# A change to a kernel

A Trainium2 kernel in raw Bass. Each change is traced through the code before it is run; then its result is given, and at the end why.

## The inputs

From the reference program:

~~~python
kernel_name = 'mk_adj_resnorm_d1_adj_r2_7bb461'
_drawn_inputs = setup_inputs
def setup_inputs(seed: int=0):
    np.random.seed(seed)
    _w = jnp.asarray
    def _rec_inputs():
        import jax
        import jax.numpy as jnp
        _gk = jax.random.key(seed)
        x = 7.22e-05 + 1 * jax.random.normal(jax.random.fold_in(_gk, 1), (16, 512, 512), jnp.float32)
        _w = (1.0 + jnp.arange(512, dtype=jnp.float32)) ** (-0.5)
        _w = _w / _w.mean()
        _pij = jnp.clip(0.0078125 * _w[:, None] * _w[None, :], 0.0, 1.0)
        _a = jax.random.uniform(jax.random.fold_in(_gk, 2), (512, 512)) < _pij
        _a = jnp.logical_or(_a, jnp.eye(512, dtype=bool))
        _af = _a.astype(jnp.float32)
        adj = _af
        return (x, adj)
    x, adj = _rec_inputs()
    def _L0_gnn_setup():
        import jax, jax.numpy as jnp
        import numpy as np
        EPS = 1e-08
        def _row_stochastic_causal(A, causal_mask):
            A = A * causal_mask
            deg = jnp.maximum(A.sum(axis=-1, keepdims=True), EPS)
            return A / deg
        key = jax.random.key(seed)
        k = jax.random.split(key, 5)
        B, N, D = (4, 1024, 512)
        s = 1.0 / np.sqrt(D)
        h = jax.random.normal(k[0], (B, N, D), dtype=jnp.float32)
        W_lang = jax.random.normal(k[1], (D, D), dtype=jnp.float32) * s
        W_grav = jax.random.normal(k[2], (D, D), dtype=jnp.float32) * s
        W_V = jax.random.normal(k[3], (D, D), dtype=jnp.float32) * s
        W_O = jax.random.normal(k[4], (D, D), dtype=jnp.float32) * s
        causal_mask = jnp.tril(jnp.ones((N, N), dtype=jnp.float32))
        gate_logit = jnp.zeros((), jnp.float32)
        log_sigma = jnp.zeros((), jnp.float32)
        return {'h': h, 'causal_mask': causal_mask, 'W_lang': W_lang, 'W_grav': W_grav, 'W_V': W_V, 'W_O': W_O, 'gate_logit': gate_logit, 'log_sigma': log_sigma}
    _L0_gnn_all = _L0_gnn_setup()
    _L0_gnn_in = {k: v for k, v in _L0_gnn_all.items() if k in ('W_lang', 'W_grav', 'W_V', 'W_O', 'gate_logit', 'log_sigma')}
    del _L0_gnn_all
    return {'x': x, 'adj': adj, 'L0_gnn_W_lang': _L0_gnn_in['W_lang'], 'L0_gnn_W_grav': _L0_gnn_in['W_grav'], 'L0_gnn_W_V': _L0_gnn_in['W_V'], 'L0_gnn_W_O': _L0_gnn_in['W_O'], 'L0_gnn_gate_logit': _L0_gnn_in['gate_logit'], 'L0_gnn_log_sigma': _L0_gnn_in['log_sigma']}
def setup_inputs(seed=0):
    import zlib
    import numpy as np
    out = dict(_drawn_inputs(seed))
    spreads = {}
    factors = {}
    for name, (base, spread) in spreads.items():
        noise = np.random.default_rng([zlib.crc32(name.encode()), seed]).standard_normal(out[name].shape)
        drawn = base * np.exp(spread * noise) if base else spread * noise
        out[name] = jnp.asarray(drawn.astype(out[name].dtype))
    for name, factor in factors.items():
        out[name] = (out[name] * factor).astype(out[name].dtype)
    return out
~~~

## The kernel

This version passes the check below. Parts that the changes do not touch are left out, as marked.

~~~python
from contextlib import ExitStack
import concourse.bass as bass
from concourse import mybir
ALU = mybir.AluOpType
ACT = mybir.ActivationFunctionType
F32 = mybir.dt.float32
F32R = mybir.dt.float32r
P = 128
EPS_DEG = 1e-8
EPS_NORM = 1e-8
EPS_LN = 1e-5
RING = 4
Q = 32
WARM_UP = 10
G_BLOCKS = [(0, 1, 2), (1, 2, 3), (2, 3), (0, 3)]
OFF_BLOCKS = [(i, j) for i in range(4) for j in G_BLOCKS[i] if j != i]
START = [(kind, k) for k in range(4) for kind in ("xT", "wgT")] + [("wlT", k) for k in range(4)]
PROLOGUE = ([("zg", k) for k in range(4)] + [("zl", k) for k in range(3)] + [("wvo", k) for k in range(4)]
            + [("zl", 3)] + [("u", k) for k in range(4)])
BATCH = ([("zg", 1, 0), ("hsq", 0, 0), ("zg", 1, 1), ("zg", 1, 2), ("zg", 1, 3), ("r", 0, 0), ("zl", 1, 0),
          ("zl", 1, 1), ("zl", 1, 2), ("zl", 1, 3), ("u", 1, 0), ("u", 1, 1), ("u", 1, 2), ("u", 1, 3)]
         + [("out", 0, i) for i in range(4)])
LAST = (BATCH[:10]
# ... lines 24 to 26 left out
SPLIT = ("zg", "zl", "u", "kT")
def splits(tiles):
    return [t for t in tiles if t[0] in SPLIT]
class Stream:
    def __init__(self, names, tiles, split, first):
        self.place = {t: n for n, t in enumerate(names)}
        self.place_split = {t: n for n, t in enumerate(splits(names))}
        self.tiles, self.split, self.first = tiles, split, first
    def number(self, name):
        return self.tiles + self.place[name]
    def upto(self, name):
        return self.tiles + (self.place[name] + 1)
    def split_upto(self, name):
        return self.split + (self.place_split[name] + 1)
    def bank(self, name):
        return (self.first + self.place[name]) % RING
def graph_attention(nc, x, adj, w_lang, w_grav, w_v, w_o, gate_logit, log_sigma, out):
    B, N, D = x.shape
    T = N // P
    QN = P // Q
# ... lines 47 to 53 left out
    def natural(w):
        return w.rearrange("(t p) d -> p t d", p=P)
    with ExitStack() as ctx:
        def sb(name, shape, dt=F32):
            return ctx.enter_context(nc.sbuf_tensor(name, shape, dt))
        def sem(name):
            return ctx.enter_context(nc.semaphore(name))
        def hi_lo(name):
            return sb(name + "_hi", [P, T, D], F32R), sb(name + "_lo", [P, T, D], F32R)
# ... lines 63 to 69 left out
        al = sb("al", [P, T, N])
# ... lines 71 to 84 left out
        sum_l = sb("sum_l", [P, T])
        deg = sb("deg", [P, 5, T])
        scale_g = sb("scale_g", [P, T])
        scale_l = sb("scale_l", [P, T])
        bn = sb("bn", [P, T, 6])
        mv = sb("mv", [P, T, 2])
# ... lines 91 to 95 left out
        gate_exp, sigma, gate_1p = scal[:, 2:3], scal[:, 3:4], scal[:, 4:5]
        w_l, w_g, sigma2, inv_sigma2 = scal[:, 5:6], scal[:, 6:7], scal[:, 7:8], scal[:, 8:9]
        wg_nat, wl_nat, wo_blocks, wv_nat, wv, woT = al, ag, mask_r, xb, u[1], kT
        y_last = xb
        g_bank = [ctx.enter_context(nc.psum_tensor(f"g_bank{i}", [P, N], F32)) for i in range(T)]
        ring = [ctx.enter_context(nc.psum_tensor(f"ring{i}", [P, N], F32)) for i in range(RING)]
# ... lines 102 to 113 left out
        stream_ready, hi_written, evacuated = sem("stream_ready"), sem("hi_written"), sem("evacuated")
        gg_rows, gg_diag, gg_off, gg_full = sem("gg_rows"), sem("gg_diag"), sem("gg_off"), sem("gg_full")
        gg_copied, gl_copied = sem("gg_copied"), sem("gl_copied")
        gl_rows, gl_diag, gl_off, gl_full = sem("gl_rows"), sem("gl_diag"), sem("gl_off"), sem("gl_full")
# ... lines 118 to 120 left out
        exp_arg, exp_done, ag_masked, ag_scaled = sem("exp_arg"), sem("exp_done"), sem("ag_masked"), sem("ag_scaled")
        al_masked, k_ready = sem("al_masked"), sem("k_ready")
        deg_step = sem("deg_step")
        DEG_G, DEG_ALL = 3, 7
        bn_written, moments, var_ready, rstd_ready, y_done = (
            sem("bn_written"), sem("moments"), sem("var_ready"), sem("rstd_ready"), sem("y_done"))
        k_blocks = sem("k_blocks")
        kT_hi_written = sem("kT_hi_written")
        kT_split = sem("kT_split")
        off_stored = sem("off_stored")
        off_loaded = sem("off_loaded")
        k_turned = nc.dram_tensor("k_turned", [T, P, N], F32).ap()
        k_by_part = k_turned.rearrange("t (b j) (d r) -> t d j b r", j=Q, d=QN)
        k_stored = [sem(f"k_stored{i}") for i in range(T)]
        k_loaded = [sem(f"k_loaded{i}") for i in range(T)]
        off_turned = nc.dram_tensor("off_turned", [2, P, len(OFF_BLOCKS) * P], F32).ap()
        off_by_part = off_turned.rearrange("g (b j) (d r) -> g d j b r", j=Q, d=QN)
        off_wide = off[:, :, :].rearrange("p s n -> p (s n)")
        block = ctx.enter_context(nc.Block())
        def all_batches(engine, batch, last_two):
            per, per_split = len(BATCH), len(splits(BATCH))
            for b in range(B - 2):
                batch(b, b % 2, Stream(BATCH, b * per + n_pro, b * per_split + n_pro, b * per % RING))
            b = B - 2
            last_two(b, Stream(LAST, b * per + n_pro, b * per_split + n_pro, 0))
        @block.sync
        def _(sp):
            def load_blocks(tile, blocks, loaded):
                for a in range(QN):
                    sp.dma_start(tile[a * Q:(a + 1) * Q, :, :].rearrange("j k (c i) -> j k c i", i=Q),
                                 blocks[a]).then_inc(loaded, 16)
            def store_rows(b, rows=y):
                for i in range(T):
                    sp.wait_ge(y_done, b * T + (i + 1))
                    sp.dma_start(out_rows[b][i], rows[:, i, :]).then_inc(stored, 16)
            def load_residual(b):
                sp.wait_ge(stored, b * (16 * T))
                sp.dma_start(y[:, :, :], x_rows[b]).then_inc(y_loaded, 16)
            for k in range(T):
                sp.dma_start(y[:, :, k * P:(k + 1) * P], x_rows[0][:, :, k * P:(k + 1) * P])\
                    .then_inc(x0_loaded[k], 16)
            sp.dma_start(wl_nat[:, :, :], natural(w_lang)).then_inc(wl_loaded, 16)
            sp.dma_start(wv_nat[:, :, :], natural(w_v)).then_inc(wv_loaded, 16)
            load_blocks(wo_blocks, w_o_blocks, wo_loaded)
            sp.dma_start(gate_in, gate_logit.to_broadcast([P, 1])).then_inc(scalars_loaded, 16)
            sp.dma_start(sig_in, log_sigma.to_broadcast([P, 1])).then_inc(scalars_loaded, 16)
            sp.dma_start(mask[:, :, :], natural(adj)).then_inc(adj_loaded, 16)
            sp.wait_ge(wv_split, T)
            load_blocks(xb, x_blocks[1], xb_loaded)
            def turn_off(which, b, rows_done):
                g = ("g", "l").index(which)
                sp.wait_ge(rows_done, b * T + T)
                sp.dma_start(off_turned[g], off_wide).then_inc(off_stored, 16)
                sp.wait_ge(off_stored, b * 32 + (g + 1) * 16)
                for d in range(QN):
                    sp.dma_start(off_wide[d * Q:(d + 1) * Q, :].rearrange("j (b r) -> j b r", b=QN),
                                 off_by_part[g, d]).then_inc(off_loaded, 16)
            def turn_k(b):
                for i in range(T):
                    sp.wait_ge(k_blocks, b * T + (i + 1))
                    sp.dma_start(k_turned[i], ag[:, i, :]).then_inc(k_stored[i], 16)
                    if i:
                        fetch_k(b, i - 1)
                fetch_k(b, T - 1)
            def fetch_k(b, i):
                sp.wait_ge(k_stored[i], b * 16 + 16)
                for d in range(QN):
                    sp.dma_start(al[d * Q:(d + 1) * Q, i, :].rearrange("j (b r) -> j b r", b=QN),
                                 k_by_part[i, d]).then_inc(k_loaded[i], 16)
            def load_x(b):
                sp.wait_ge(whole_transposed, b * T)
                load_blocks(xb, x_blocks[b], xb_loaded)
            def batch(b, parity, stream):
                turn_off("g", b, gg_off)
                load_x(b + 2)
                turn_off("l", b, gl_off)
                if b:
                    load_residual(b)
                turn_k(b)
                store_rows(b)
            def last_two(b, stream):
                turn_off("g", b, gg_off)
                turn_off("l", b, gl_off)
                load_residual(b)
                turn_k(b)
                sp.wait_ge(whole_transposed, b * T + 2 * T)
                sp.dma_start(y_last[:, :, :], x_rows[b + 1]).then_inc(y_last_loaded, 16)
                store_rows(b)
                store_rows(b + 1, y_last)
            all_batches(sp, batch, last_two)
            sp.wait_ge(stored, 16 * T * B)
        @block.tensor
        def _(pe):
            def claim_bank(n):
                if not isinstance(n, int) or n >= RING:
                    pe.wait_ge(evacuated, n - (RING - 1))
            def transposed(bank, blocks):
                for j, blk in enumerate(blocks):
                    last = nc.tensor.transpose(bank[:, j * P:(j + 1) * P], blk, ident[:, :])
                return last
            def product_step(psum, left, right, k):
                (lh, ll), (rh, rl) = left(k), right(k)
                nc.tensor.matmul(psum, lh, rh, start=k == 0, stop=False)
                nc.tensor.matmul(psum, lh, rl, start=False, stop=False)
                return nc.tensor.matmul(psum, ll, rh, start=False, stop=k == T - 1)
            def product(psum, left, right):
                for k in range(T):
                    last = product_step(psum, left, right, k)
                return last
            def column_block(pair, i):
                return lambda k: tuple(t[:, k, i * P:(i + 1) * P] for t in pair)
            def whole_row(pair):
                return lambda k: tuple(t[:, k, :] for t in pair)
            def project(bank, kind, i):
                if kind == "zg":
                    last = product(bank[:, :], column_block(wgT, i), whole_row(xT))
                elif kind == "zl":
                    last = product(bank[:, :], column_block(wlT, i), whole_row(xT))
                else:
                    last = product(bank[:, :], column_block(xT, i), whole_row(wvo))
                last.then_inc(stream_ready, 1)
            def gram_row(z, i, rows_done):
                step = G_BLOCKS[i][1] - G_BLOCKS[i][0]
                cols = slice(G_BLOCKS[i][0], G_BLOCKS[i][-1] + 1, step)
                psum = g_bank[i][:, :].rearrange("p (c n) -> p c n", n=P)[:, cols, :]
                right = [t[:, :, :].rearrange("p k (c n) -> p k c n", n=P) for t in z]
                product(psum, column_block(z, i), lambda k: tuple(t[:, k, cols, :] for t in right))\
                    .then_inc(rows_done, 1)
            def mirror(full):
                for s, (i, j) in enumerate(OFF_BLOCKS):
                    last = nc.tensor.transpose(g_bank[j][:, i * P:(i + 1) * P], off[:, s, :], ident[:, :])
                last.then_inc(full, 1)
# ... lines 253 to 267 left out
            def start_zg_step(k):
                pe.wait_ge(start_evacuated, START.index(("wgT", k)) + 1)
                for i in range(T):
                    last = product_step(ring[i][:, :], column_block(wgT, i), whole_row(xT), k)
                    if k == T - 1:
                        last.then_inc(stream_ready, 1)
# ... lines 274 to 283 left out
            for n, (kind, i) in enumerate(PROLOGUE):
# ... lines 285 to 293 left out
                elif (kind, i) == ("u", 0):
                    pe.wait_ge(evacuated, PROLOGUE.index(("wvo", T - 1)) + 1)
                if kind == "wvo":
                    product(bank[:, :], column_block(wv, i), whole_row(woT)).then_inc(stream_ready, 1)
                else:
                    project(bank, kind, i)
            class Steps:
                def __init__(self, b, stream):
                    self.b, self.stream = b, stream
                def begin(self, name):
                    claim_bank(self.stream.number(name))
                    return ring[self.stream.bank(name)]
                def gram_g(self, db, row_tiles=range(T)):
                    for i in row_tiles:
                        gram_row(zg, i, gg_rows)
                def gram_l(self, db):
                    for i in range(T):
                        pe.wait_ge(exp_arg, (self.b + db) * T + (i + 1))
                        gram_row(zl, i, gl_rows)
                def mirror_g(self, db):
                    pe.wait_ge(gg_off, (self.b + db) * T + T)
                    mirror(gg_full)
                    self.hsq_as_rows(db)
                def hsq_as_rows(self, db):
                    pe.wait_ge(hsq_widened, (self.b + db) + 1)
                    self.column_as_rows("hsq", db, hsq_wide)
                def mirror_l(self, db):
                    pe.wait_ge(gl_off, (self.b + db) * T + T)
                    mirror(gl_full)
                def r_as_rows(self, db):
                    pe.wait_ge(r_widened, (self.b + db) + 1)
                    self.column_as_rows("r", db, r_wide)
                def column_as_rows(self, kind, db, wide):
                    bank = self.begin((kind, db, 0))
                    nc.tensor.transpose(bank[:, 0:P], wide[:, :, :].rearrange("p s t -> p (s t)"), ident[:, :])\
                        .then_inc(stream_ready, 1)
                def project(self, kind, i):
                    bank = self.begin((kind, 1, i))
                    if (kind, i) == ("zg", 0):
                        pe.wait_ge(whole_split, self.b * T + 2 * T)
                    project(bank, kind, i)
                def transpose_k(self, db, i):
                    bank = self.begin(("kT", db, i))
                    pe.wait_ge(k_ready, (self.b + db) * T + (i + 1))
                    transposed(bank, [al[:, i, j * P:(j + 1) * P] for j in range(T)]).then_inc(stream_ready, 1)
                def aggregate(self, db, i, parity, by_dma=False):
                    bank = self.begin(("out", db, i))
                    if by_dma:
                        pe.wait_ge(kT_split, self.b * T + (i + 1))
                    else:
                        pe.wait_ge(evacuated, self.stream.upto(("kT", db, i)))
                    kT_i = [t[:, i, :].rearrange("p (k n) -> p k n", n=P) for t in kT]
                    product(bank[:, :], lambda k: tuple(t[:, k, :] for t in kT_i), whole_row(u[parity]))\
                        .then_inc(stream_ready, 1)
            def batch(b, parity, stream):
                s = Steps(b, stream)
                s.gram_g(0)
                s.project("zg", 0)
                s.hsq_as_rows(0)
                s.project("zg", 1)
                s.project("zg", 2)
                s.gram_l(0)
                s.project("zg", 3)
                s.r_as_rows(0)
                for i in range(T):
                    s.project("zl", i)
                for i in range(T):
                    s.project("u", i)
                for i in range(T):
                    s.aggregate(0, i, parity, by_dma=True)
            def last_two(b, stream):
                s = Steps(b, stream)
                s.gram_g(0)
                s.project("zg", 0)
                s.hsq_as_rows(0)
                s.project("zg", 1)
                s.project("zg", 2)
                s.gram_l(0)
                s.project("zg", 3)
                s.r_as_rows(0)
                for i in range(T):
                    s.project("zl", i)
                s.project("u", 0)
                pe.wait_ge(evacuated, stream.upto(("zg", 1, T - 1)))
                pe.wait_ge(al_masked, b * T + T)
                s.gram_g(1)
                s.aggregate(0, 0, 0, by_dma=True)
                s.mirror_g(1)
                s.aggregate(0, 1, 0, by_dma=True)
                s.gram_l(1)
                s.aggregate(0, 2, 0, by_dma=True)
                s.r_as_rows(1)
                s.mirror_l(1)
                s.project("u", 1)
                s.project("u", 2)
                s.project("u", 3)
                s.transpose_k(1, 0)
                s.aggregate(0, 3, 0, by_dma=True)
                s.transpose_k(1, 1)
                pe.wait_ge(evacuated, stream.upto(("u", 1, T - 1)))
                for i in range(T):
                    s.aggregate(1, i, 1)
                    if i + 2 < T:
                        s.transpose_k(1, i + 2)
            all_batches(pe, batch, last_two)
        @block.scalar
        def _(act):
            act.wait_ge(neg_half_ready, 1)
            nc.scalar.activation(gate_1p, neg_half[:, 0:1], ACT.Exp).then_inc(table_loaded, 1)
            for k in range(T):
                act.dma_start(wg_nat[:, :, k * P:(k + 1) * P], natural(w_grav)[:, :, k * P:(k + 1) * P])\
                    .then_inc(wg_loaded[k], 16)
            def split_hi(bank, ready, pair, i):
                act.wait_ge(stream_ready, ready)
                nc.scalar.activation(pair[0][:, i, :], bank[:, :], ACT.Copy).then_inc(hi_written, 1)
            def whole_hi_part(b, k, pair):
                act.wait_ge(whole_transposed, b * T + (k + 1))
                nc.scalar.activation(pair[0][:, k, :], whole[:, k % 2, :], ACT.Copy).then_inc(whole_hi, 1)
            for n, (kind, k) in enumerate(START):
                act.wait_ge(start_ready, n + 1)
                nc.scalar.activation({"xT": xT, "wgT": wgT, "wlT": wlT}[kind][0][:, k, :], g_bank[n % T][:, :],
                                     ACT.Copy).then_inc(start_hi, 1)
            for n, (kind, i) in enumerate(PROLOGUE):
                split_hi(ring[n % RING], n + 1, {"zg": zg, "zl": zl, "wvo": wvo, "u": u[0]}[kind], i)
                if (kind, i) == ("zg", T - 1):
                    act.wait_ge(wv_loaded, 16)
                    for k in range(T):
                        nc.scalar.activation(wv[0][:, k, :], wv_nat[:, k, :], ACT.Copy).then_inc(wv_hi, 1)
                        if k:
                            whole_hi_part(0, k - 1, woT)
                    whole_hi_part(0, T - 1, woT)
                    act.wait_ge(scalars_loaded, 32)
                    nc.scalar.activation(gate_exp, gate_in, ACT.Exp, scale=-1.0).then_inc(scalar_exps, 1)
                    nc.scalar.activation(sigma, sig_in, ACT.Exp).then_inc(scalar_exps, 1)
            for k in range(T):
                whole_hi_part(1, k, xT)
            act.wait_ge(scalar_step, 5)
            class Steps:
                def __init__(self, b, stream):
                    self.b, self.stream = b, stream
                def hi(self, kind, db, i, pair):
                    name = (kind, db, i)
                    split_hi(ring[self.stream.bank(name)], self.stream.upto(name), pair, i)
                def hi_k(self, i):
                    act.wait_ge(k_loaded[i], self.b * (16 * QN) + 16 * QN)
                    nc.scalar.activation(kT[0][:, i, :].rearrange("p (k b i) -> p k b i", k=T, i=Q),
                                         al[:, i, :].rearrange("p (b k i) -> p k b i", k=T, i=Q), ACT.Copy)\
                        .then_inc(kT_hi_written, 1)
                def copy_off(self, db, diag_read, done, row_tiles=range(T)):
                    for i in row_tiles:
                        mine = [s for s, (a, _) in enumerate(OFF_BLOCKS) if a == i]
                        j0 = OFF_BLOCKS[mine[0]][1]
                        act.wait_ge(diag_read, (self.b + db) * T + (i + 1))
                        nc.scalar.activation(off[:, mine[0]:mine[-1] + 1, :],
                                             g_bank[i][:, j0 * P:(j0 + len(mine)) * P]
                                             .rearrange("p (c n) -> p c n", n=P), ACT.Copy).then_inc(done, 1)
                def copy_mirrors(self, which, done, banks):
                    act.wait_ge(off_loaded, self.b * (32 * QN) + (16 * QN) * (("g", "l").index(which) + 1))
                    mirrored = off_wide.rearrange("p (b s i) -> p s b i", b=QN, i=Q)
                    for j in banks:
                        mine = [s for s, (_, c) in enumerate(OFF_BLOCKS) if c == j]
                        i0 = OFF_BLOCKS[mine[0]][0]
                        nc.scalar.activation(
                            g_bank[j][:, i0 * P:(i0 + len(mine)) * P].rearrange("p (s b i) -> p s b i", b=QN, i=Q),
                            mirrored[:, mine[0]:mine[-1] + 1, :, :], ACT.Copy).then_inc(done, 1)
                def widen(self, db, ready, count, col, wide, done):
                    act.wait_ge(ready, count)
                    nc.scalar.activation(wide[:, :, :], col[:, :].unsqueeze(1).to_broadcast([P, P // T, T]),
                                         ACT.Copy).then_inc(done, 1)
                def widen_hsq(self, db):
                    self.widen(db, gg_diag, (self.b + db) * T + T, hsq, hsq_wide, hsq_widened)
                def widen_r(self, db):
                    self.widen(db, r_ready, (self.b + db) + 1, r, r_wide, r_widened)
                def exp(self, db, i):
                    act.wait_ge(exp_arg, (self.b + db) * T + (i + 1))
                    nc.scalar.activation(ag[:, i, :], ag[:, i, :], ACT.Exp, scale=inv_sigma2).then_inc(exp_done, 1)
                def scale_ag(self, db, row_tiles=range(T)):
                    act.wait_ge(deg_step, (self.b + db) * DEG_ALL + DEG_G)
                    for i in row_tiles:
                        nc.scalar.activation(ag[:, i, :], ag[:, i, :], ACT.Copy, scale=scale_g[:, i:i + 1])\
                            .then_inc(ag_scaled, 1)
            def until_zl(s):
                s.widen_hsq(0)
                s.hi("zg", 1, 0, zg)
                s.hi("zg", 1, 1, zg)
                s.copy_mirrors("g", gg_copied, range(T))
                s.exp(0, 0)
                s.hi("zg", 1, 2, zg)
                s.exp(0, 1)
                s.exp(0, 2)
                s.exp(0, 3)
                s.widen_r(0)
                s.scale_ag(0, range(2))
                s.hi("zg", 1, 3, zg)
                s.scale_ag(0, range(2, T))
                s.hi("zl", 1, 0, zl)
                s.copy_mirrors("l", gl_copied, range(T))
                for i in range(1, T):
                    s.hi("zl", 1, i, zl)
            def batch(b, parity, stream):
                s = Steps(b, stream)
                until_zl(s)
                for i in range(3):
                    s.hi("u", 1, i, u[1 - parity])
                s.hi_k(0)
                s.hi("u", 1, 3, u[1 - parity])
                for i in range(1, T):
                    s.hi_k(i)
                for k in range(T):
                    whole_hi_part(b + 2, k, xT)
            def last_two(b, stream):
                s = Steps(b, stream)
                until_zl(s)
                s.hi("u", 1, 0, u[1])
                s.copy_off(1, gg_diag, gg_off, range(T - 1))
                s.hi_k(0)
                s.copy_off(1, gg_diag, gg_off, [T - 1])
                s.widen_hsq(1)
                for i in range(1, T):
                    s.hi_k(i)
                for i in range(T):
                    s.exp(1, i)
                s.copy_off(1, gl_diag, gl_off)
                s.widen_r(1)
                s.scale_ag(1)
                s.hi("u", 1, 1, u[1])
                s.hi("u", 1, 2, u[1])
                s.hi("u", 1, 3, u[1])
                s.hi("kT", 1, 0, kT)
                for i in range(1, T):
                    s.hi("kT", 1, i, kT)
            all_batches(act, batch, last_two)
        @block.vector
        def _(dve):
            def split_lo(bank, hi_count, pair, i):
                dve.wait_ge(hi_written, hi_count)
                nc.vector.tensor_tensor(pair[1][:, i, :], bank[:, :], pair[0][:, i, :].bitcast(F32),
                                        ALU.subtract).then_inc(evacuated, 1)
            def whole_transpose(b, k, blocks):
                if k >= 2:
                    dve.wait_ge(whole_split, b * T + (k - 1))
                elif not isinstance(b, int) or b > 0:
                    dve.wait_ge(whole_split, (b - 1) * T + (k + 3))
                nc.vector.transpose(whole[:, k % 2, :], blocks[:, k, :]).then_inc(whole_transposed, 1)
            def whole_lo_part(b, k, pair):
                dve.wait_ge(whole_hi, b * T + (k + 1))
                nc.vector.tensor_tensor(pair[1][:, k, :], whole[:, k % 2, :], pair[0][:, k, :].bitcast(F32),
                                        ALU.subtract).then_inc(whole_split, 1)
            def x_transpose(b, k):
                if k == 0:
                    dve.wait_ge(xb_loaded, b * (16 * QN))
                whole_transpose(b, k, xb)
            for n, (kind, k) in enumerate(START):
# ... lines 547 to 550 left out
            for n, (kind, i) in enumerate(PROLOGUE):
# ... lines 552 to 555 left out
                if (kind, i) == ("zg", T - 1):
                    dve.wait_ge(wo_loaded, 16 * QN)
                    whole_transpose(0, 0, wo_blocks)
                    whole_transpose(0, 1, wo_blocks)
# ... lines 560 to 563 left out
                if (kind, i) == ("zl", 0):
                    dve.wait_ge(table_loaded, 1)
                    dve.wait_ge(scalar_exps, 2)
                    nc.vector.tensor_scalar_add(gate_1p, gate_exp, 1.0).then_inc(scalar_step, 1)
                    nc.vector.tensor_tensor(sigma2, sigma, sigma, ALU.mult).then_inc(scalar_step, 1)
                    dve.wait_ge(scalar_step, 2)
                    nc.vector.reciprocal(w_l, gate_1p).then_inc(scalar_step, 1)
                    nc.vector.reciprocal(inv_sigma2, sigma2).then_inc(scalar_step, 1)
                    dve.wait_ge(scalar_step, 4)
                    nc.vector.tensor_scalar(w_g, w_l, -1.0, 1.0, ALU.mult, ALU.add).then_inc(scalar_step, 1)
            for k in range(T):
                whole_lo_part(1, k, xT)
# ... lines 576 to 580 left out
            class Steps:
                def __init__(self, b, stream):
                    self.b, self.stream = b, stream
                def rows(self, db, i):
                    return (self.b + db) * T + (i + 1)
                def lo(self, kind, db, i, pair):
                    name = (kind, db, i)
                    split_lo(ring[self.stream.bank(name)], self.stream.split_upto(name), pair, i)
                def diagonals(self, db, rows_done, factor, col, done, row_tiles=range(T), turned=None):
                    for i in row_tiles:
                        dve.wait_ge(rows_done, self.rows(db, i))
                        nc.vector.scalar_tensor_tensor(
                            out=diag_out[:, i, :], in0=g_bank[i][:, i * P:(i + 1) * P], scalar=factor,
# ... lines 594 to 601 left out
                def repeat_row(self, kind, db):
                    bank = ring[self.stream.bank((kind, db, 0))]
                    dve.wait_ge(stream_ready, self.stream.upto((kind, db, 0)))
                    nc.vector.memset(wait_carrier[:, ("hsq", "r").index(kind)], 0.0)
                    for t in range(T):
                        last = nc.vector.stream_shuffle(row[:, t * P:(t + 1) * P], bank[:, 0:P], [t] * Q)
                    last.then_inc(evacuated, 1)
                def exponent(self, db, i, copied=False):
                    if copied:
                        dve.wait_ge(gg_copied, self.rows(db, i))
                        if i == 0:
                            dve.wait_ge(evacuated, self.stream.upto(("hsq", db, 0)))
                    nc.vector.scalar_tensor_tensor(
                        out=ag[:, i, :], in0=g_bank[i][:, :], scalar=hsq[:, i:i + 1], in1=row[:, :],
                        op0=ALU.subtract, op1=ALU.subtract).then_inc(exp_arg, 1)
                def exponents_row(self, db):
                    self.repeat_row("hsq", db)
                    self.exponents_full(db)
                def exponents_full(self, db):
                    dve.wait_ge(gg_full, 1)
                    dve.wait_ge(evacuated, self.stream.upto(("hsq", db, 0)))
                def mask_ag(self, db, i):
                    dve.wait_ge(exp_done, self.rows(db, i))
                    nc.vector.scalar_tensor_tensor(
                        out=ag[:, i, :], in0=ag[:, i, :], scalar=1.0, in1=mask[:, i, :],
                        op0=ALU.min, op1=ALU.mult, accum_out=sum_g[:, i:i + 1]).then_inc(ag_masked, 1)
                def scale_of_ag(self, db):
                    dve.wait_ge(ag_masked, self.rows(db, T - 1))
                    step = (self.b + db) * DEG_ALL
                    nc.vector.tensor_scalar_max(deg[:, 0, :], sum_g[:, :], EPS_DEG).then_inc(deg_step, 1)
                    dve.wait_ge(deg_step, step + 1)
                    nc.vector.reciprocal(deg[:, 1, :], deg[:, 0, :]).then_inc(deg_step, 1)
                    dve.wait_ge(deg_step, step + 2)
                    nc.vector.tensor_scalar_mul(scale_g[:, :], deg[:, 1, :], w_g).then_inc(deg_step, 1)
                def clamp_norms(self, db):
                    dve.wait_ge(gl_diag, self.rows(db, T - 1))
                    nc.vector.tensor_scalar_max(nsq_max[:, :], nsq[:, :], EPS_NORM * EPS_NORM)\
                        .then_inc(r_clamped, 1)
                def scale_first_mask(self, db):
                    dve.wait_ge(evacuated, self.stream.upto(("r", db, 0)))
                    nc.vector.tensor_tensor(mask_r[:, 0, :], mask[:, 0, :], row[:, :], ALU.mult)\
                        .then_inc(first_mask_r_ready, 1)
                def mask_al(self, db, i, copied=False):
                    if copied:
                        dve.wait_ge(gl_copied, self.rows(db, T - 1))
                    elif db == 0 and self.b < B - 2:
                        pass
                    elif i == 0:
                        dve.wait_ge(gl_full, 1)
                    if db == 0:
                        dve.wait_ge(mask_r_ready, self.rows(0, i))
                    elif i == 0:
                        dve.wait_ge(first_mask_r_ready, 1)
                    else:
                        dve.wait_ge(mask_r_ready, (self.b + db) * T + i)
                    nc.vector.scalar_tensor_tensor(
                        out=al[:, i, :], in0=g_bank[i][:, :], scalar=0.0, in1=mask_r[:, i, :],
                        op0=ALU.max, op1=ALU.mult, accum_out=sum_l[:, i:i + 1]).then_inc(al_masked, 1)
                def scale_of_al(self, db, first=0, end=T, earlier=0):
                    dve.wait_ge(al_masked, self.rows(db, end - 1))
                    step = (self.b + db) * DEG_ALL + (earlier * (DEG_ALL - DEG_G))
                    c = slice(first, end)
                    nc.vector.tensor_tensor(deg[:, 2, c], sum_l[:, c], r[:, c], ALU.mult).then_inc(deg_step, 1)
                    dve.wait_ge(deg_step, step + 4)
                    nc.vector.tensor_scalar_max(deg[:, 3, c], deg[:, 2, c], EPS_DEG).then_inc(deg_step, 1)
                    dve.wait_ge(deg_step, step + 5)
                    nc.vector.reciprocal(deg[:, 4, c], deg[:, 3, c]).then_inc(deg_step, 1)
                    dve.wait_ge(deg_step, step + 6)
                    nc.vector.scalar_tensor_tensor(out=scale_l[:, c], in0=deg[:, 4, c], scalar=w_l, in1=r[:, c],
                                                   op0=ALU.mult, op1=ALU.mult).then_inc(deg_step, 1)
                    dve.wait_ge(deg_step, step + 7)
                def combine(self, db, i):
                    dve.wait_ge(ag_scaled, self.rows(db, i))
                    nc.vector.scalar_tensor_tensor(
                        out=al[:, i, :], in0=al[:, i, :], scalar=scale_l[:, i:i + 1], in1=ag[:, i, :],
                        op0=ALU.mult, op1=ALU.add).then_inc(k_ready, 1)
                def turn_k(self, i):
                    dve.wait_ge(k_ready, self.rows(0, i))
                    nc.vector.transpose(ag[:, i, :].rearrange("p (d k i) -> p k d i", d=QN, i=Q), al[:, i, :])\
                        .then_inc(k_blocks, 1)
                def lo_k(self, i):
                    dve.wait_ge(kT_hi_written, self.rows(0, i))
                    nc.vector.tensor_tensor(kT[1][:, i, :].rearrange("p (k b i) -> p k b i", k=T, i=Q),
                                            al[:, i, :].rearrange("p (b k i) -> p k b i", k=T, i=Q),
                                            kT[0][:, i, :].bitcast(F32).rearrange("p (k b i) -> p k b i", k=T, i=Q),
                                            ALU.subtract).then_inc(kT_split, 1)
                def y(self, db):
                    return y_last if db else y
                def residual(self, db, i):
                    name, y_b = ("out", db, i), self.y(db)
                    if i == 0:
                        if db:
                            dve.wait_ge(y_last_loaded, 16)
                        else:
                            dve.wait_ge(y_loaded, self.b * 16)
                    dve.wait_ge(stream_ready, self.stream.upto(name))
                    nc.vector.tensor_tensor(y_b[:, i, :], ring[self.stream.bank(name)][:, :], y_b[:, i, :], ALU.add)\
                        .then_inc(evacuated, 1)
                def row_sums(self, db, i):
                    y_b = self.y(db)
                    dve.wait_ge(evacuated, self.stream.upto(("out", db, i)))
                    nc.vector.bn_stats(bn[:, i, :], y_b[:, i, :]).then_inc(bn_written, 1)
                def statistics(self, db, i):
                    dve.wait_ge(mask_ready, 1)
                    dve.wait_ge(bn_written, self.rows(db, i))
                    nc.vector.bn_aggr(mv[:, i, :], bn[:, i, :]).then_inc(moments, 1)
                    dve.wait_ge(moments, self.rows(db, i))
                    nc.vector.tensor_scalar_add(var_eps[:, i:i + 1], mv[:, i, 1:2], EPS_LN).then_inc(var_ready, 1)
                def normalise(self, db, i):
                    dve.wait_ge(rstd_ready, self.rows(db, i))
                    nc.vector.tensor_scalar(self.y(db)[:, i, :], self.y(db)[:, i, :], mv[:, i, 0:1], rstd[:, i:i + 1],
                                            ALU.subtract, ALU.mult).then_inc(y_done, 1)
            def until_k(s):
                s.diagonals(0, gg_rows, 0.5, hsq, gg_diag, turned=gg_off)
                s.lo("zg", 1, 0, zg)
                s.repeat_row("hsq", 0)
                s.lo("zg", 1, 1, zg)
                for i in range(T):
                    s.exponent(0, i, copied=True)
                s.mask_ag(0, 0)
                s.lo("zg", 1, 2, zg)
                s.diagonals(0, gl_rows, 1.0, nsq, gl_diag, [0], turned=gl_off)
                s.mask_ag(0, 1)
# ... lines 725 to 730 left out
                s.clamp_norms(0)
                s.lo("zg", 1, 3, zg)
                s.repeat_row("r", 0)
                s.lo("zl", 1, 0, zl)
                s.mask_al(0, 0, copied=True)
                s.mask_al(0, 1)
                s.lo("zl", 1, 1, zl)
                s.mask_al(0, 2)
                s.mask_al(0, 3)
                s.scale_of_al(0)
                s.combine(0, 0)
                s.lo("zl", 1, 2, zl)
                s.turn_k(0)
                s.combine(0, 1)
                s.combine(0, 2)
                s.turn_k(1)
                s.combine(0, 3)
                s.turn_k(2)
                s.lo("zl", 1, 3, zl)
                s.turn_k(3)
            def batch(b, parity, stream):
                s = Steps(b, stream)
                u_next = u[1 - parity]
                until_k(s)
                s.lo("u", 1, 0, u_next)
                s.lo("u", 1, 1, u_next)
                x_transpose(b + 2, 0)
                x_transpose(b + 2, 1)
                s.lo_k(0)
                s.lo("u", 1, 2, u_next)
                s.lo("u", 1, 3, u_next)
                for i in range(1, T):
                    s.lo_k(i)
                whole_lo_part(b + 2, 0, xT)
                s.residual(0, 0)
                x_transpose(b + 2, 2)
                s.row_sums(0, 0)
                whole_lo_part(b + 2, 1, xT)
                s.statistics(0, 0)
                x_transpose(b + 2, 3)
                s.residual(0, 1)
                s.normalise(0, 0)
                s.row_sums(0, 1)
                whole_lo_part(b + 2, 2, xT)
                s.statistics(0, 1)
                whole_lo_part(b + 2, 3, xT)
                s.residual(0, 2)
                s.normalise(0, 1)
                s.row_sums(0, 2)
                s.statistics(0, 2)
                s.residual(0, 3)
                s.normalise(0, 2)
                s.row_sums(0, 3)
                s.statistics(0, 3)
                s.normalise(0, T - 1)
            def last_two(b, stream):
                s = Steps(b, stream)
                until_k(s)
                s.lo("u", 1, 0, u[1])
                s.diagonals(1, gg_rows, 0.5, hsq, gg_diag, range(T - 1))
                s.lo_k(0)
                s.diagonals(1, gg_rows, 0.5, hsq, gg_diag, [T - 1])
                for i in range(1, T):
                    s.lo_k(i)
                s.residual(0, 0)
                s.row_sums(0, 0)
                s.exponents_row(1)
                for i in range(T):
                    s.exponent(1, i)
                s.statistics(0, 0)
                s.mask_ag(1, 0)
                s.residual(0, 1)
                s.row_sums(0, 1)
                s.mask_ag(1, 1)
                s.normalise(0, 0)
                s.statistics(0, 1)
                s.mask_ag(1, 2)
                s.diagonals(1, gl_rows, 1.0, nsq, gl_diag)
                s.clamp_norms(1)
                s.mask_ag(1, 3)
                s.scale_of_ag(1)
                s.normalise(0, 1)
                s.residual(0, 2)
                s.repeat_row("r", 1)
                s.scale_first_mask(1)
                s.mask_al(1, 0)
                s.scale_of_al(1, end=1)
                s.combine(1, 0)
                s.lo("u", 1, 1, u[1])
                s.mask_al(1, 1)
                s.mask_al(1, 2)
                s.row_sums(0, 2)
                s.lo("u", 1, 2, u[1])
                s.mask_al(1, 3)
                s.scale_of_al(1, first=1, earlier=1)
                s.combine(1, 1)
                s.combine(1, 2)
                s.lo("u", 1, 3, u[1])
                s.lo("kT", 1, 0, kT)
                s.combine(1, 3)
                s.residual(0, 3)
                s.lo("kT", 1, 1, kT)
                s.row_sums(0, 3)
                s.statistics(0, 2)
                s.statistics(0, 3)
                s.normalise(0, 2)
                s.normalise(0, 3)
                for i in range(T):
                    s.residual(1, i)
                    s.row_sums(1, i)
                    if i + 2 < T:
                        s.lo("kT", 1, i + 2, kT)
                    s.statistics(1, i)
                    if i:
                        s.normalise(1, i - 1)
                s.normalise(1, T - 1)
            all_batches(dve, batch, last_two)
        @block.gpsimd
        def _(pool):
# ... lines 850 to 863 left out
            def inverse_norms(b):
                pool.wait_ge(r_clamped, b + 1)
                nc.gpsimd.tensor_tensor(r[:, :], nsq_max[:, :], neg_half[:, :], ALU.pow).then_inc(r_ready, 1)
            def scale_mask(stream, db, first=0):
                pool.wait_ge(evacuated, stream.upto(("r", db, 0)))
                for i in range(first, T):
                    nc.gpsimd.tensor_tensor(mask_r[:, i, :], mask[:, i, :], row[:, :], ALU.mult)\
                        .then_inc(mask_r_ready, 1)
            def inverse_deviations(b, row_tiles=range(T)):
                for i in row_tiles:
                    pool.wait_ge(var_ready, b * T + (i + 1))
                    nc.gpsimd.tensor_tensor(rstd[:, i:i + 1], var_eps[:, i:i + 1], neg_half[:, 0:1], ALU.pow)\
                        .then_inc(rstd_ready, 1)
            def batch(b, parity, stream):
                inverse_norms(b)
                scale_mask(stream, 0)
                inverse_deviations(b)
            def last_two(b, stream):
                inverse_norms(b)
                scale_mask(stream, 0)
                inverse_deviations(b, range(2))
                inverse_norms(b + 1)
                scale_mask(stream, 1, first=1)
                inverse_deviations(b, [2, 3])
                inverse_deviations(b + 1)
            all_batches(pool, batch, last_two)
_INS = ["x", "adj", "L0_gnn_W_lang", "L0_gnn_W_grav", "L0_gnn_W_V", "L0_gnn_W_O", "L0_gnn_gate_logit",
        "L0_gnn_log_sigma"]
def kernel(**inputs):
# ... lines 893 to 898 left out
    for name in _INS:
# ... lines 900 to 903 left out
        args.append(nc.dram_tensor(f"in_{name}_dram", a.shape, _mybir.dt.from_np(a.dtype), kind="ExternalInput").ap())
    shape = arrays["in_x_dram"].shape
    args.append(nc.dram_tensor("out_0_dram", shape, _mybir.dt.float32, kind="ExternalOutput").ap())
# ... lines 907 to 910 left out
~~~

## The check

Each version is built for the chip and then run in the instruction-level simulator with its race detector on. The run must end, and the outputs must be finite and agree with the reference within bounds. A version can fail by a data race, a semaphore race, a deadlock, NaN or inf, wrong values, a read of memory that it has not written, or a refusal by the build. The simulator fills memory that was never written with NaN and refuses most reads of bytes that still belong to an earlier tile.

## Change 1, to the kernel above

~~~diff
--- before.py
+++ after.py
@@ -136,6 +136,18 @@
         off_turned = nc.dram_tensor("off_turned", [2, P, len(OFF_BLOCKS) * P], F32).ap()
         off_by_part = off_turned.rearrange("g (b j) (d r) -> g d j b r", j=Q, d=QN)
         off_wide = off[:, :, :].rearrange("p s n -> p (s n)")
+        def fetch_off(engine, which, b, parts):
+            g = ("g", "l").index(which)
+            engine.wait_ge(off_stored, b * 32 + (g + 1) * 16)
+            for d in parts:
+                engine.dma_start(off_wide[d * Q:(d + 1) * Q, :].rearrange("j (b r) -> j b r", b=QN),
+                                 off_by_part[g, d]).then_inc(off_loaded, 16)
+        def fetch_k(engine, b, i, parts):
+            engine.wait_ge(k_stored[i], b * 16 + 16)
+            for d in parts:
+                engine.dma_start(al[d * Q:(d + 1) * Q, i, :].rearrange("j (b r) -> j b r", b=QN),
+                                 k_by_part[i, d]).then_inc(k_loaded[i], 16)
+        SP_PARTS, ACT_PARTS = (0, 1), (2, 3)
         block = ctx.enter_context(nc.Block())
         def all_batches(engine, batch, last_two):
             per, per_split = len(BATCH), len(splits(BATCH))
@@ -171,22 +183,14 @@
                 g = ("g", "l").index(which)
                 sp.wait_ge(rows_done, b * T + T)
                 sp.dma_start(off_turned[g], off_wide).then_inc(off_stored, 16)
-                sp.wait_ge(off_stored, b * 32 + (g + 1) * 16)
-                for d in range(QN):
-                    sp.dma_start(off_wide[d * Q:(d + 1) * Q, :].rearrange("j (b r) -> j b r", b=QN),
-                                 off_by_part[g, d]).then_inc(off_loaded, 16)
+                fetch_off(sp, which, b, SP_PARTS)
             def turn_k(b):
                 for i in range(T):
                     sp.wait_ge(k_blocks, b * T + (i + 1))
                     sp.dma_start(k_turned[i], ag[:, i, :]).then_inc(k_stored[i], 16)
                     if i:
-                        fetch_k(b, i - 1)
-                fetch_k(b, T - 1)
-            def fetch_k(b, i):
-                sp.wait_ge(k_stored[i], b * 16 + 16)
-                for d in range(QN):
-                    sp.dma_start(al[d * Q:(d + 1) * Q, i, :].rearrange("j (b r) -> j b r", b=QN),
-                                 k_by_part[i, d]).then_inc(k_loaded[i], 16)
+                        fetch_k(sp, b, i - 1, SP_PARTS)
+                fetch_k(sp, b, T - 1, SP_PARTS)
             def load_x(b):
                 sp.wait_ge(whole_transposed, b * T)
                 load_blocks(xb, x_blocks[b], xb_loaded)
@@ -475,6 +479,7 @@
             def until_zl(s):
                 s.widen_hsq(0)
                 s.hi("zg", 1, 0, zg)
+                fetch_off(act, "g", s.b, ACT_PARTS)
                 s.hi("zg", 1, 1, zg)
                 s.copy_mirrors("g", gg_copied, range(T))
                 s.exp(0, 0)
@@ -483,9 +488,10 @@
                 s.exp(0, 2)
                 s.exp(0, 3)
                 s.widen_r(0)
-                s.scale_ag(0, range(2))
+                s.scale_ag(0, range(1))
                 s.hi("zg", 1, 3, zg)
-                s.scale_ag(0, range(2, T))
+                fetch_off(act, "l", s.b, ACT_PARTS)
+                s.scale_ag(0, range(1, T))
                 s.hi("zl", 1, 0, zl)
                 s.copy_mirrors("l", gl_copied, range(T))
                 for i in range(1, T):
@@ -493,19 +499,29 @@
             def batch(b, parity, stream):
                 s = Steps(b, stream)
                 until_zl(s)
-                for i in range(3):
-                    s.hi("u", 1, i, u[1 - parity])
+                s.hi("u", 1, 0, u[1 - parity])
+                fetch_k(act, b, 0, ACT_PARTS)
+                fetch_k(act, b, 1, ACT_PARTS)
+                s.hi("u", 1, 1, u[1 - parity])
+                fetch_k(act, b, 2, ACT_PARTS)
                 s.hi_k(0)
+                fetch_k(act, b, 3, ACT_PARTS)
+                s.hi("u", 1, 2, u[1 - parity])
+                s.hi_k(1)
                 s.hi("u", 1, 3, u[1 - parity])
-                for i in range(1, T):
-                    s.hi_k(i)
+                s.hi_k(2)
+                s.hi_k(3)
                 for k in range(T):
                     whole_hi_part(b + 2, k, xT)
             def last_two(b, stream):
                 s = Steps(b, stream)
                 until_zl(s)
                 s.hi("u", 1, 0, u[1])
+                fetch_k(act, b, 0, ACT_PARTS)
+                fetch_k(act, b, 1, ACT_PARTS)
                 s.copy_off(1, gg_diag, gg_off, range(T - 1))
+                fetch_k(act, b, 2, ACT_PARTS)
+                fetch_k(act, b, 3, ACT_PARTS)
                 s.hi_k(0)
                 s.copy_off(1, gg_diag, gg_off, [T - 1])
                 s.widen_hsq(1)
@@ -657,17 +673,16 @@
                     nc.vector.scalar_tensor_tensor(
                         out=al[:, i, :], in0=g_bank[i][:, :], scalar=0.0, in1=mask_r[:, i, :],
                         op0=ALU.max, op1=ALU.mult, accum_out=sum_l[:, i:i + 1]).then_inc(al_masked, 1)
-                def scale_of_al(self, db, first=0, end=T, earlier=0):
-                    dve.wait_ge(al_masked, self.rows(db, end - 1))
-                    step = (self.b + db) * DEG_ALL + (earlier * (DEG_ALL - DEG_G))
-                    c = slice(first, end)
-                    nc.vector.tensor_tensor(deg[:, 2, c], sum_l[:, c], r[:, c], ALU.mult).then_inc(deg_step, 1)
+                def scale_of_al(self, db):
+                    dve.wait_ge(al_masked, self.rows(db, T - 1))
+                    step = (self.b + db) * DEG_ALL
+                    nc.vector.tensor_tensor(deg[:, 2, :], sum_l[:, :], r[:, :], ALU.mult).then_inc(deg_step, 1)
                     dve.wait_ge(deg_step, step + 4)
-                    nc.vector.tensor_scalar_max(deg[:, 3, c], deg[:, 2, c], EPS_DEG).then_inc(deg_step, 1)
+                    nc.vector.tensor_scalar_max(deg[:, 3, :], deg[:, 2, :], EPS_DEG).then_inc(deg_step, 1)
                     dve.wait_ge(deg_step, step + 5)
-                    nc.vector.reciprocal(deg[:, 4, c], deg[:, 3, c]).then_inc(deg_step, 1)
+                    nc.vector.reciprocal(deg[:, 4, :], deg[:, 3, :]).then_inc(deg_step, 1)
                     dve.wait_ge(deg_step, step + 6)
-                    nc.vector.scalar_tensor_tensor(out=scale_l[:, c], in0=deg[:, 4, c], scalar=w_l, in1=r[:, c],
+                    nc.vector.scalar_tensor_tensor(out=scale_l[:, :], in0=deg[:, 4, :], scalar=w_l, in1=r[:, :],
                                                    op0=ALU.mult, op1=ALU.mult).then_inc(deg_step, 1)
                     dve.wait_ge(deg_step, step + 7)
                 def combine(self, db, i):
@@ -755,12 +770,13 @@
                 s.lo("u", 1, 0, u_next)
                 s.lo("u", 1, 1, u_next)
                 x_transpose(b + 2, 0)
+                s.lo_k(0)
                 x_transpose(b + 2, 1)
-                s.lo_k(0)
                 s.lo("u", 1, 2, u_next)
+                s.lo_k(1)
                 s.lo("u", 1, 3, u_next)
-                for i in range(1, T):
-                    s.lo_k(i)
+                s.lo_k(2)
+                s.lo_k(3)
                 whole_lo_part(b + 2, 0, xT)
                 s.residual(0, 0)
                 x_transpose(b + 2, 2)
@@ -814,18 +830,17 @@
                 s.repeat_row("r", 1)
                 s.scale_first_mask(1)
                 s.mask_al(1, 0)
-                s.scale_of_al(1, end=1)
+                s.mask_al(1, 1)
+                s.lo("u", 1, 1, u[1])
+                s.mask_al(1, 2)
+                s.mask_al(1, 3)
+                s.lo("u", 1, 2, u[1])
+                s.scale_of_al(1)
                 s.combine(1, 0)
-                s.lo("u", 1, 1, u[1])
-                s.mask_al(1, 1)
-                s.mask_al(1, 2)
+                s.combine(1, 1)
                 s.row_sums(0, 2)
-                s.lo("u", 1, 2, u[1])
-                s.mask_al(1, 3)
-                s.scale_of_al(1, first=1, earlier=1)
-                s.combine(1, 1)
+                s.lo("u", 1, 3, u[1])
                 s.combine(1, 2)
-                s.lo("u", 1, 3, u[1])
                 s.lo("kT", 1, 0, kT)
                 s.combine(1, 3)
                 s.residual(0, 3)
~~~

### Trace

1. The hunks in order.
 - `fetch_off` and `fetch_k` become shared functions taking an engine and parts, with `SP_PARTS, ACT_PARTS = (0, 1), (2, 3)`. They touch `off`, `al`, `off_turned`, `k_turned`, `off_stored`, `off_loaded`, `k_stored`, `k_loaded`.
 - SP fetches only quarters 0 and 1.
 - `until_zl` on ScalarE gains two `fetch_off` calls, and `scale_ag` splits as 1+3 instead of 2+2.
 - ScalarE `batch` and `last_two` gain four `fetch_k` calls each; `hi_k` and `hi("u")` interleave anew in `batch`.
 - `scale_of_al` loses its column ranges (`deg`, `scale_l`, `deg_step`).
 - VectorE `batch` moves `lo_k` and `x_transpose(b + 2, 1)`.
 - VectorE `last_two` reorders `mask_al`, `lo("u")`, `scale_of_al`, `combine`, `row_sums`.

2. Names and operands. `fetch_off` uses `off_wide` and `off_by_part`, both assigned just above it; `fetch_k` uses `al` and `k_by_part`, also assigned earlier. `s.b` is set in `Steps.__init__`. The access patterns are the old ones: 32 partitions in dim 0, later dims within the row. ScalarE already issues DMAs for `w_grav`, and the Trainium skill's DMA page gives SP and ACT as the HWDGE issuers. Nothing here is illegal.

3. Counts of `off_loaded`. For g, SP issues d=0,1 (32) and ScalarE d=2,3 (32). `copy_mirrors` waits `b*128 + 64*(g+1)`: b=0 gives 64 and 128, b=1 gives 192 and 256. Can l increments fill in for missing g ones? An l store needs `gl_off`. VectorE runs `s.exponent(0, i, copied=True)`, which waits `gg_copied` for all four rows, before `s.diagonals(0, gl_rows, ...)`. `gg_copied` comes from `copy_mirrors`, which had already waited for 64. So 64 is met only by the four g loads, each at its full 16, as the DMA page requires.

4. `off_stored` is now also waited on by ScalarE. For b=0 the thresholds are 16 and 32; for b=1, 48 and 64. SP itself waits 16 inside `fetch_off(sp, ...)` before the l store, so the two stores never overlap. The l store cannot add anything before ScalarE passes its g wait, because `gg_copied` lies after that wait on ScalarE. The next batch's g store needs `gg_off`, which VectorE produces after `mask_al(0, 0, copied=True)` waited `gl_copied`; ScalarE is past its l wait by then.

5. Are the `off` bytes safe under ScalarE's DMA? An issue order on ScalarE would not protect them, but the waits do. The g load writes partitions 64..127 after the whole store has read `off`. The l load follows the chain `copy_mirrors` g, `gg_copied`, diagonals, `gl_off`, store, `off_stored`. `off_turned[g]` is rewritten next batch only after the mirrors have consumed the loads. How `diagonals` writes `off` is partly left out; its position after the printed waits is enough.

6. Deadlock through `until_zl`? ScalarE stops at `off_stored` before `hi("zg", 1, 1)`. The store needs all four `gg_off`, which `s.diagonals(0, gg_rows, ...)` yields as the first VectorE step, fed by `gram_g(0)`, the first PE step. SP must have finished `store_rows(b-1)`, which needs `y_done` from VectorE steps that precede this batch. No arc returns to `hi zg 1`. For the l wait, `load_x(b + 2)` on SP waits `whole_transposed` at `(b+2)*4`, which is x of b+1, transposed in batch b-1 (or the prologue for b=0). `widen_r(0)` precedes the l fetch on ScalarE, and its `r_ready` already needs `clamp_norms`, hence all l diagonals. The l stop therefore closes too. Some lines of `until_k` are left out, but that gate is printed.

7. `scale_ag` 1+3 still gives four `ag_scaled` in row order; `combine(0, 0)` needs the first. The later rows wait behind the l fetch, whose store does not depend on them.

8. `fetch_k` in `batch`. ScalarE runs hi u0, fetch 0, fetch 1, hi u1, fetch 2, hi_k 0, fetch 3, hi u2, hi_k 1, hi u3, hi_k 2, hi_k 3. The stores need `k_blocks`, all four of which VectorE emits inside `until_k`, before `lo("u", 1, 0)`. VectorE's last need there is `lo("zl", 1, 3)`, whose hi part ScalarE finishes before any fetch. SP's loop stores 0, stores 1, fetches its half of 0, and so on, none of it waiting on ScalarE. VectorE then takes u0, u1, lo_k 0, u2, lo_k 1, u3, lo_k 2, lo_k 3: the same order in which ScalarE supplies them.

9. `k_loaded[i]` gets 2×16 from each queue; `hi_k` waits `b*64 + 64`, so b=0 needs 64 and b=1 needs 128. Loads for b+1 need a new `k_blocks`, after `lo_k` of b, after `hi_k` of b. No foreign increment can meet the wait. `k_stored[i]` at `b*16+16` has one store per batch, ordered by the same chain.

10. Does ScalarE's DMA into `al` quarters 2, 3 overtake a reader or writer? `combine(0, i)` wrote the row, `turn_k(i)` waited `k_ready` and read it, then `k_blocks`, the store, and `k_stored` lead to the fetch. The earlier `hi_k` and `lo_k` readers precede that through `kT_hi_written` and VectorE's later `k_ready` and `k_blocks`. `ag` is read by the store, whose completion gates all loads and hence `hi_k`. The `al` access is ordered.

11. `hi_k(0)` now runs after u1 rather than u2. It overwrites `kT`, last read by the previous batch's `aggregate`. ScalarE has already waited `stream_ready` for zg, zl and u0 of this batch, issued later on PE; the tensor page says MATMULs complete in program order. `whole_hi_part` still follows hi u3, so `xT` is no longer being read by the u products.

12. `x_transpose(b + 2, 1)` after `lo_k(0)`: its guard `whole_split` at `(b+2-1)*4 + 4` was satisfied by the prior x. No ScalarE step before `hi_k(3)` needs it.

13. `last_two`, ScalarE: fetches 0 and 1 wait only on SP's `turn_k`, whose `k_blocks` are complete from `until_k`; `load_residual(b)` needs older stores. `copy_off` needs `gg_diag` of b+1, from `gram_g(1)`, gated by `evacuated` and `al_masked`, both earlier. Fetches 2 and 3 precede `hi_k(0)`. `copy_off` writes `off` after both loads were awaited.

14. `scale_of_al(1)`: `step = (b+1)*7`; `scale_of_ag(1)` brings +3, then waits +4, +5, +6, +7 match one increment each. `sum_l` is complete by the `al_masked` wait for four rows. `r` is ordered by `repeat_row("r", 1)`, through PE and `r_widened`, back to `r_ready`.

15. VectorE reorder in `last_two`. `mask_al(1, i)` needs `mask_r_ready` at `(b+1)*4 + i`; Pool, after `inverse_deviations(b, range(2))`, whose variances are earlier, supplies 1, 2, 3. The ring-freeing order before and after is out 2, r, u1, u2, u3, kT0, out 3, kT1, so the `evacuated` counts keep their meaning. Could u2 or u3 wait on a `combine`? PE issues u1, u2, u3 before `transpose_k(1, 0)`, and with four banks u3 needs only residual(0, 2) freed. `transpose_k(1, 0)` needs `combine(1, 0)`, ahead of `lo("u", 1, 3)`; `lo("kT", 1, 0)` comes after. `hi u1` sits behind `scale_ag(1)`, whose three deg steps precede. No cycle appears. `combine(1, 3)` precedes `lo("kT", 1, 1)` and everything later.

16. Weighing: no fault was found in the printed lines. The riskiest access is ScalarE's DMA into `off` and `al` from a second queue on shared semaphores; it is closed by `engine.wait_ge(off_stored, ...)` and `engine.wait_ge(k_stored[i], b * 16 + 16)` at issue and by the full-count waits in `copy_mirrors` and `hi_k`. The forecast is that the version passes, with the left-out `LAST` order and `diagonals` body as the remaining doubt.

Verdict before the run: it passes the check (chance of passing: 88 in 100).

### Result

The version passed the check. It also gave the right result on a Trainium2 chip.

## Why change 1 passed

A near version deadlocked:

~~~text
DeadlockException: Deadlock detected!
simulate(): machine quiescent with 69 timeline(s) still parked — deadlock:
  core 0 I-10307: parked on SemWait { wait: SyncWait { sync_type: semaphore, id: 164, ant_name: Some("kT_hi_written"), wait_mode: sem_ge_imm, wait_value: Some(57), wait_reg: None }, receive_overhead_ns: 7 }
  core 0 I-10728: parked on SemWait { wait: SyncWait { sync_type: semaphore, id: 160, ant_name: Some("var_ready"), wait_mode: sem_ge_imm, wait_value: Some(57), wait_reg: None }, receive_overhead_ns: 35 }
[cut]
~~~

From that version to this one:

~~~diff
--- before.py
+++ after.py
@@ -523,6 +523,6 @@
                 fetch_k(act, b, 2, ACT_PARTS)
                 fetch_k(act, b, 3, ACT_PARTS)
+                s.hi_k(0)
                 s.copy_off(1, gg_diag, gg_off, [T - 1])
-                s.hi_k(0)
                 s.widen_hsq(1)
                 for i in range(1, T):
~~~

The riskiest place is ScalarE's `last_two`. VectorE runs `s.diagonals(1, gg_rows, 0.5, hsq, gg_diag, range(T - 1))`, then `s.lo_k(0)`, then the diagonal for `[T - 1]`. `lo_k(0)` waits for `kT_hi_written`, which only `hi_k` increments. `copy_off(1, gg_diag, gg_off, [T - 1])` waits for the last `gg_diag`. So ScalarE must run `s.hi_k(0)` before that last `copy_off`, and here it does.

The new fetches keep this order. `k_blocks` is complete after `until_k`, and SP's stores do not wait on those ScalarE steps. `hi_k(0)` therefore gets its 64 increments of `k_loaded[0]` per batch.

The near version put that `copy_off` ahead of `s.hi_k(0)`, which closes a cycle between ScalarE and VectorE. Its message shows a wait for `kT_hi_written` at 57. With B = 16, b = 14 and T = 4, that is `lo_k(0)`'s `self.rows(0, 0)` = 14·4+1. Pool's `var_ready` at 57 is downstream of the stalled VectorE. The ScalarE wait falls in the cut part; by the written order it is `copy_off`'s wait for `gg_diag` at 15·4+4 = 64.

The deciding rule comes from the code: each engine's block runs in its written order, so a wait must not stand ahead of a step of its own engine on which the awaited increment depends. The near version on a chip: not run.

The trace in hindsight. The forecast was right. Step 13 covered the deciding place only in part. It gated `copy_off` by `gram_g(1)`, `evacuated` and `al_masked`, and placed the fetches before `hi_k(0)`. It did not follow the last row's `gg_diag` behind VectorE's `lo_k(0)`, the edge on which the near version hung.

Recounts of steps 3, 4, 9, 12 and 14 agree with the code: 64 and 128 for `off_loaded`, 16 and 32 for `off_stored`, `b*64 + 64` for `k_loaded[i]`.

Step 15's bank order rests on the left-out `LAST`, and step 5 on a partly left-out `diagonals`. The pass settles those doubts for the simulator, and the separate chip run gave the right result.

To carry over. When DMA issues and waits are inserted into one engine's stream beside steps that alternate with another engine, write both orders side by side and check, row by row, that each wait's increment does not sit behind a step this engine has yet to run.
